# A change to a kernel

A Trainium2 kernel in raw Bass. Each change is traced through the code before it is run; then its result is given, and at the end why.

## The inputs

From the reference program:

~~~python
kernel_name = 'mk_decoder_preln_d1_seqx_r8_82e9e4'
~~~

The reference program's inputs, by name, type and shape:

~~~text
x: float32 [32, 128, 128]
ctx_1024: float32 [32, 128, 128]
L0_attn_W_qk: float32 [128, 1024]
L0_attn_b_qk: float32 [1024]
L0_attn_W_v: float32 [128, 512]
L0_attn_b_v: float32 [512]
L0_attn_W_out: float32 [512, 128]
L0_attn_b_out: float32 [128]
L0_attn_ln_gamma: float32 [128]
L0_attn_ln_beta: float32 [128]
L0_ffn_w1: float32 [512, 128]
L0_ffn_conv_w: float32 [512, 1, 3]
L0_ffn_conv_b: float32 [512]
L0_ffn_w2: float32 [128, 512]
~~~

## The kernel

This version passes the check below. Parts that the changes do not touch are left out, as marked.

~~~python
import concourse.bass as bass
from concourse import mybir
from contextlib import ExitStack
F32 = mybir.dt.float32
F32R = mybir.dt.float32r
BF16 = mybir.dt.bfloat16
ALU = mybir.AluOpType
ACT = mybir.ActivationFunctionType
AX = mybir.AxisListType
def decoder_layer_kernel(nc, x, ctx_in, w_qk, b_qk, w_v, b_v, w_out, b_out, ln_gamma, ln_beta,
                         ffn_w1, conv_w, conv_b, ffn_w2, out):
    B, S, D = x.shape
    P = 128
    HD = w_v.shape[1]
    DH = 64
    NHD = HD // P
    HPH = HD // DH // 2
    CH = ffn_w1.shape[0]
    NC = CH // P
    GB = 4
    NG = B // GB
    N = GB * S
    NHALF = 2 * GB
    BLK = 32
    NBLK = S // BLK
    KR = HPH * NBLK
    DE = DH + 1
    RSQRT2 = 2.0 ** -0.5
    LN_EPS = 1e-5
    DEN_EPS = 1e-8
    LOG_FORGET = -1.1920930376163766e-07
    QMAX = 127.0
    QFLOOR = 1e-5
    ROUND = 1.5 * 2.0 ** 23
    N_WEIGHTS = 9
    POOL_SETUP = 5 + HPH + NBLK
    POOL_IDENT = 2
    SU_DVE_QK, SU_DVE_V, SU_DVE_WABS, SU_DVE_TERN, SU_DVE_ALL = 4, 5, 6, 11, 12
    C_CTX, C_XH2, C_SCORES, C_VALUES, NPC = 1, 2, 3, 4, 5
    Q_XQ, Q_UP, NPQ = 1, (None, 2, None, 3), 3
    D_UP = (1, None, 2, None)
    D_HTR, D_QTR, D_DOWN, NPD = 3, 7, 9, 9
    stack = ExitStack()
    with stack:
        def sb(name, shape, dt=F32):
            return stack.enter_context(nc.sbuf_tensor(name, shape, dt))
        def bank(name):
            return stack.enter_context(nc.psum_tensor(name, [P, 512], F32))
        per = {}
        def sem(name, n=0, at_start=0):
            s = stack.enter_context(nc.semaphore(name))
            per[id(s)] = n, at_start
            return s
# ... lines 54 to 169 left out
        su_dve = sem("su_dve")
        su_act = sem("su_act")
        su_pe = sem("su_pe")
        NPA = 1 + 2 * NHD + GB
# ... lines 174 to 224 left out
        hs_ok = sem("hs_ok", NC)
        am2_ok = sem("am2_ok", GB)
        hq_ok = sem("hq_ok", GB)
        xo_ok = sem("xo_ok", 1)
        stored = sem("stored", 16, 16)
        FIRST_BANKS = (pa, po, pst[1])
        A_QK = {3: 0, 4: 3, 5: 6}, {3: 1, 4: 4, 5: 7}, {3: 2, 4: 5}
        def nth(s, g, n):
            each, at_start = per[id(s)]
            return at_start + each * g + n
        def past(s, g, n):
            value = nth(s, g, n)
            return not isinstance(value, int) or value > 0
        def steps(eng, step, first_a):
            first_a(0)
            step(0, 0, a=True, b=True, c=False, d=False, more=True)
            step(1, 1, a=True, b=True, c=True, d=False, more=True)
            with eng.Fori(0, NG // 2 - 2) as i:
                step(2 + 2 * i, 0, a=True, b=True, c=True, d=True, more=True)
                step(3 + 2 * i, 1, a=True, b=True, c=True, d=True, more=True)
            step(NG - 2, 0, a=True, b=True, c=True, d=True, more=False)
            step(NG - 1, 1, a=False, b=True, c=True, d=True, more=False)
            step(NG, 0, a=False, b=False, c=True, d=True, more=False)
            step(NG + 1, 1, a=False, b=False, c=False, d=True, more=False)
# ... lines 249 to 253 left out
        def _(sp):
            def load_x(g):
                if past(xr_ok, g, 0):
                    sp.wait_ge(xr_ok, nth(xr_ok, g, 0))
                sp.dma_start(xin[:, :, :], x_g[g]).then_inc(x_loaded, 16)
            def load_ctx(g, p):
                if past(pc_filled, g - 1, 0):
                    sp.wait_ge(pc_filled, nth(pc_filled, g - 1, 0))
                sp.dma_start(ctxv[p][:, :, 0:D], ctx_g[g]).then_inc(ctx_loaded[p], 16)
            def store(g):
                sp.wait_ge(xo_ok, nth(xo_ok, g, 1))
                sp.dma_start(out_g[g], xo[:, :, :]).then_inc(stored, 16)
            def step(g, p, a, b, c, d, more):
                if b:
                    load_ctx(g, p)
                if more:
                    load_x(g + 2)
                if d:
                    store(g - 2)
            load_x(0)
            sp.dma_start(wv_raw[:, :], w_v).then_inc(wqkv_in, 16)
            sp.dma_start(wout[:, :, :], w_out.rearrange("(c p) n -> p c n", p=P)).then_inc(w_in, 16)
            sp.dma_start(w1_raw[:, :, :], ffn_w1.rearrange("(c p) d -> p c d", p=P)).then_inc(w_in, 16)
            sp.dma_start(w2_raw[:, :], ffn_w2).then_inc(stored, 16)
            steps(sp, step, lambda g: load_x(g + 1))
            if past(stored, NG, 0):
                sp.wait_ge(stored, nth(stored, NG, 0))
        @block.gpsimd
        def _(pool):
            def link(ins, n):
                ins.then_inc(pool_c, 1)
                pool.wait_ge(pool_c, n)
            nc.gpsimd.memset(half_pow[:, :], -0.5)
            nc.gpsimd.memset(neg_one[:, :], -1.0)
# ... lines 288 to 291 left out
            def power(src, dst):
                return nc.gpsimd.tensor_tensor(dst, src, half_pow[:, :], ALU.pow)
            def stage_a(g, p):
                pool.wait_ge(a_stats, nth(a_stats, g, 1))
                nc.gpsimd.tensor_tensor(a_nm[:, :], a_mv[:, :, 0], neg_one[:, :], ALU.mult)
                nc.gpsimd.tensor_tensor(a_ve[:, :], a_mv[:, :, 1], eps_col[:, :], ALU.add)\
                  .then_inc(a_pool, 1)
                pool.wait_ge(a_pool, nth(a_pool, g, 1))
                if past(xh_ok, g, 0):
                    pool.wait_ge(xh_ok, nth(xh_ok, g, 0))
                power(a_ve[:, :], a_rstd[:, :]).then_inc(a_pool, 1)
                pool.wait_ge(a_pool, nth(a_pool, g, 2))
                nc.gpsimd.tensor_tensor(a_nb[:, :], a_nm[:, :], a_rstd[:, :], ALU.mult).then_inc(a_rstd_ok, 1)
            stage_a(0, 0)
# ... lines 306 to 323 left out
            def carry_wait(n):
                nc.gpsimd.tensor_tensor(pool_pad[:, n:n + 1], half_pow[:, 0:1], half_pow[:, 0:1], ALU.add)
            def stage_a_residual(g, p):
                pool.wait_ge(xh_ok, nth(xh_ok, g, 1))
                carry_wait(GB)
                nc.gpsimd.tensor_scalar(xc[:, :, :], xh[:, :, :], RSQRT2, 1.0, ALU.mult, ALU.mult)\
                  .then_inc(a_pool, 1)
                pool.wait_ge(a_pool, nth(a_pool, g, 3))
                nc.gpsimd.tensor_tensor(xc[:, :, :], xc[:, :, :], xin[:, :, :], ALU.add).then_inc(a_pool, 1)
                pool.wait_ge(a_pool, nth(a_pool, g, 4))
                if past(x1_ok, g - 1, 0):
                    pool.wait_ge(x1_ok, nth(x1_ok, g - 1, 0))
                nc.gpsimd.tensor_tensor(xr[p][:, :, :], xc[:, :, :],
                                        beta_c[:, :].unsqueeze(1).to_broadcast([P, GB, D]), ALU.add)\
                  .then_inc(xr_ok, 1)
            def stage_c_rstd(g, n):
                pool.wait_ge(ln_stats, nth(ln_stats, g, n))
                if n == 1:
                    nc.gpsimd.tensor_tensor(c_nm[:, :], c_mv[:, :, 0], neg_one[:, :], ALU.mult)
                nc.gpsimd.tensor_tensor(c_ve[:, :], c_mv[:, :, 1], eps_col[:, :], ALU.add)\
                  .then_inc(c_pool, 1)
                pool.wait_ge(c_pool, nth(c_pool, g, (1, 4, 5)[n - 1]))
                if n == 1:
                    power(c_ve[:, :], c_rstd[:, :]).then_inc(c_pool, 1)
                    pool.wait_ge(c_pool, nth(c_pool, g, 2))
                    nc.gpsimd.tensor_tensor(c_nb[:, :], c_nm[:, :], c_rstd[:, :], ALU.mult).then_inc(ln_rstd, 1)
                else:
                    power(c_ve[:, :], c_rstd[:, :]).then_inc(ln_rstd, 1)
            def stage_c_residual(g, p):
                pool.wait_ge(yn_ok, nth(yn_ok, g, 1))
                nc.gpsimd.tensor_tensor(yg[:, :, :], yn[:, :, :],
                                        gamma_c[:, :].unsqueeze(1).to_broadcast([P, GB, D]), ALU.mult)\
                  .then_inc(c_pool, 1)
                pool.wait_ge(c_pool, nth(c_pool, g, 3))
                nc.gpsimd.tensor_tensor(x1[:, :, :], yg[:, :, :], xr[p][:, :, :], ALU.add)\
                  .then_inc(x1_ok, 1)
            def stage_c_phi(g, n, dst):
                pool.wait_ge(ph_4_ok, nth(ph_4_ok, g, n))
                nc.gpsimd.tensor_tensor(dst[:, :], ph_4[:, :], ph_u[:, :], ALU.mult).then_inc(phi_ok, 1)
            def stage_d_quant(g, b):
                pool.wait_ge(pd_drained, nth(pd_drained, g, D_HTR + b))
                carry_wait(b)
                nc.gpsimd.tensor_scalar(hq[b][:, :], hr[b % 2][:, :], -ROUND, 1.0, ALU.add, ALU.mult)\
                  .then_inc(hq_ok, 1)
            def step(g, p, a, b, c, d, more):
                if a:
                    stage_a(g + 1, 1 - p)
                if c:
                    stage_c_phi(g - 1, 1, ck)
                    stage_c_rstd(g - 1, 1)
                    stage_c_residual(g - 1, 1 - p)
                if a:
                    stage_a_residual(g + 1, 1 - p)
                if c:
                    stage_c_rstd(g - 1, 2)
                if d:
                    stage_d_quant(g - 2, 0)
                    stage_d_quant(g - 2, 1)
                if c:
                    stage_c_phi(g - 1, 2, cq)
                if d:
                    stage_d_quant(g - 2, 2)
                    stage_d_quant(g - 2, 3)
                if c:
                    stage_c_rstd(g - 1, 3)
            def first_a(g):
                pool.wait_ge(su_dve, SU_DVE_ALL)
                stage_a_residual(g, 0)
            steps(pool, step, first_a)
        @block.scalar
        def _(act):
            act.dma_start(wqk_raw[:, :, :, :], w_qk.rearrange("k (c p w) -> k c p w", p=P, w=2)).then_inc(wqkv_in, 16)
            act.dma_start(bqk[:, :, :], b_qk.rearrange("(c p w) -> p c w", p=P, w=2)).then_inc(w_in, 16)
            act.dma_start(bv[:, :], b_v.rearrange("(c p) -> p c", p=P), allow_slow_non_contiguous=True).then_inc(w_in, 16)
            for r, vec in enumerate((b_out, ln_gamma, ln_beta)):
# ... lines 399 to 401 left out
            def normalise(dst, src, rstd, nb):
                for b in range(GB):
                    last = nc.scalar.activation(dst[:, b, :], src[:, b, :], ACT.Identity, bias=nb[:, b:b + 1],
                                                scale=rstd[:, b:b + 1])
                return last
            def stage_a_norm(g):
                act.wait_ge(a_rstd_ok, nth(a_rstd_ok, g, 1))
                if past(xr_ok, g, 0):
                    act.wait_ge(xr_ok, nth(xr_ok, g, 0))
                if past(pa_filled, g - 1, 1):
                    act.wait_ge(pa_filled, nth(pa_filled, g - 1, 1))
                normalise(xh, xin, a_rstd, a_nb).then_inc(xh_ok, 1)
            def stage_c_out_scale(g):
                act.wait_ge(ln_rstd, nth(ln_rstd, g, 1))
                normalise(yn, yb, c_rstd, c_nb).then_inc(yn_ok, 1)
            def stage_a_hi(g):
                act.wait_ge(pa_filled, nth(pa_filled, g, 1))
                nc.scalar.activation(xt_hi[:, :], pa[:, :], ACT.Copy).then_inc(xt_hi_ok, 1)
            def stage_a_qk(g, p, n, banks=(pa,)):
                c, w = n // 2, n % 2
                act.wait_ge(pa_filled, nth(pa_filled, g, 2 + n))
                nc.scalar.activation((qt, kt)[w][p][:, c, :], banks[n % len(banks)][:, :], ACT.Identity,
                                     bias=bqk[:, c, w:w + 1]).then_inc(pa_drained, 1)
            def stage_a_v(g, p, b, banks=(pa,)):
                act.wait_ge(pa_filled, nth(pa_filled, g, 2 + 2 * NHD + b))
                src = banks[(2 * NHD + b) % len(banks)]
                nc.scalar.activation(v[p][:, b, :, 0:DH], src[:, :].rearrange("p (h d) -> p h d", d=DH),
                                     ACT.Copy).then_inc(pa_drained, 1)
            def stage_b_exp(g, k):
                act.wait_ge(st_shifted, nth(st_shifted, g, k + 1))
                if past(po_filled, g, k - 1):
                    act.wait_ge(po_filled, nth(po_filled, g, k - 1))
                nc.scalar.activation(probs[k % 2][:, :], pst[k % 2][:, :], ACT.Exp,
                                     scale=DH ** -0.5).then_inc(probs_ok, 1)
            def stage_b_ot(g, b):
                act.wait_ge(pot_filled, nth(pot_filled, g, b + 1))
                if past(py_filled, g, b):
                    act.wait_ge(py_filled, nth(py_filled, g, b))
                nc.scalar.activation(ot[:, :, :], pot[:, :].rearrange("p (c s) -> p c s", s=S),
                                     ACT.Copy).then_inc(pot_drained, 1)
            def stage_c_exp(g, n, place):
                act.wait_ge(pc_filled, nth(pc_filled, g, place))
                nc.scalar.activation(ph_r[:, :], pc[:, :], ACT.Relu, scale=-1.0).then_inc(ph_relu, 1)
                act.wait_ge(ph_relu, nth(ph_relu, g, n))
                nc.scalar.activation(ph_e[:, :], ph_r[:, :], ACT.Exp, scale=-1.0).then_inc(ph_exp, 1)
            def stage_c_squares(g, n):
                act.wait_ge(pc_drained, nth(pc_drained, g, (C_CTX, C_XH2)[n - 1]))
                nc.scalar.activation(ph_2[:, :], ph_u[:, :], ACT.Square).then_inc(ph_sq, 1)
                act.wait_ge(ph_sq, nth(ph_sq, g, n))
                if n > 1:
                    act.wait_ge(phi_ok, nth(phi_ok, g, n - 1))
                nc.scalar.activation(ph_4[:, :], ph_2[:, :], ACT.Square).then_inc(ph_4_ok, 1)
            def stage_d_xqt_hi(g):
                act.wait_ge(pq_filled, nth(pq_filled, g, Q_XQ))
                nc.scalar.activation(xqt_hi[:, :], pc[:, :], ACT.Copy).then_inc(xqt_hi_ok, 1)
            def stage_d_conv(g, c):
                if c % 2:
                    act.wait_ge(pq_filled, nth(pq_filled, g, Q_UP[c]))
                else:
                    act.wait_ge(pd_filled, nth(pd_filled, g, D_UP[c]))
                h = (pd, pc)[c % 2]
                nc.scalar.activation(hc[c][:, :, :], h[:, :].rearrange("p (b s) -> p b s", s=S),
                                     ACT.Identity, bias=convb[:, c:c + 1],
                                     scale=convw_m[:, c, 1:2]).then_inc(conv_mid, 1)
            def stage_d_tanh(g, c):
                if c % 2:
                    act.wait_ge(pq_drained, nth(pq_drained, g, Q_UP[c]))
                else:
                    act.wait_ge(pd_drained, nth(pd_drained, g, D_UP[c]))
                if c >= 2:
                    act.wait_ge(hs_ok, nth(hs_ok, g, c - 1))
                nc.scalar.activation(hth[c % 2][:, :, :], hc[c][:, :, :], ACT.Tanh,
                                     scale=0.5).then_inc(tanh_ok, 1)
            def stage_d_round(g, b):
                act.wait_ge(am2_ok, nth(am2_ok, g, b + 1))
                if b >= 2:
                    act.wait_ge(hq_ok, nth(hq_ok, g, b - 1))
                nc.scalar.activation(hr[b % 2][:, :], pd[:, :], ACT.Identity, bias=round_col[:, :],
                                     scale=am2_s[:, b:b + 1]).then_inc(pd_drained, 1)
            def stage_d_hqt(g, pair):
                act.wait_ge(pd_filled, nth(pd_filled, g, D_QTR + pair))
                nc.scalar.activation(hqt[:, 2 * pair:2 * pair + 2, :, :],
                                     pd[:, :].bitcast(BF16).rearrange("p (b c s) -> p b c s", b=2, s=S),
                                     ACT.Copy).then_inc(pd_drained, 1)
            def step(g, p, a, b, c, d, more):
                q = 1 - p
                for k in range(NHALF):
# ... lines 489 to 493 left out
                    if c:
                        if k == 0:
                            stage_c_exp(g - 1, 1, C_CTX)
                        if k == 1:
                            stage_c_squares(g - 1, 1)
                            stage_b_ot(g - 1, GB - 1)
                    if b and k > 1 and k % 2:
                        stage_b_ot(g, k // 2 - 1)
                    if a:
                        if k == 1:
                            stage_a_norm(g + 1)
                        if k == 2:
                            stage_a_hi(g + 1)
                        if k in A_QK[0]:
                            stage_a_qk(g + 1, q, A_QK[0][k])
                        if k >= 6:
                            stage_a_v(g + 1, q, 2 * k - 12)
                    if d:
                        if k == 2:
                            stage_d_conv(g - 2, 0)
                        if k == 3:
                            stage_d_conv(g - 2, 2)
                            stage_d_tanh(g - 2, 1)
                    if c and k == 5:
                        stage_c_exp(g - 1, 2, C_XH2)
                    if b:
                        stage_b_exp(g, k)
                    if a and k in A_QK[1]:
                        stage_a_qk(g + 1, q, A_QK[1][k])
                    if d:
                        if k == 1:
                            stage_d_xqt_hi(g - 2)
                        if k == 2:
                            stage_d_tanh(g - 2, 0)
                            stage_d_conv(g - 2, 1)
                        if k == 3:
                            stage_d_conv(g - 2, 3)
                            if a:
                                stage_a_qk(g + 1, q, A_QK[2][k])
                            stage_d_tanh(g - 2, 2)
                        if k == 4:
                            stage_d_tanh(g - 2, 3)
                        if k == 5:
                            stage_d_round(g - 2, 1)
                        if k == 6:
# ... lines 539 to 541 left out
                            stage_d_hqt(g - 2, 1)
                    if c:
                        if k == 2:
                            stage_c_out_scale(g - 1)
                        if k == 5:
                            stage_c_squares(g - 1, 2)
                    if a:
                        if k in A_QK[2] and not (d and k == 3):
                            stage_a_qk(g + 1, q, A_QK[2][k])
                        if k >= 6:
                            stage_a_v(g + 1, q, 2 * k - 11)
            def first_a(g):
                stage_a_norm(g)
                stage_a_hi(g)
                act.wait_ge(w_in, 16 * N_WEIGHTS)
                for n in range(2 * NHD):
                    stage_a_qk(g, 0, n, FIRST_BANKS)
                act.wait_ge(pool_c, POOL_SETUP)
                nc.scalar.activation(decay_e[:, :], decay[:, :], ACT.Exp, scale=LOG_FORGET).then_inc(su_act, 1)
                for b in range(GB):
                    stage_a_v(g, 0, b, FIRST_BANKS)
            steps(act, step, first_a)
        @block.vector
        def _(dve):
            su = [0]
            def link(ins):
                su[0] += 1
                ins.then_inc(su_dve, 1)
                dve.wait_ge(su_dve, su[0])
            nc.vector.memset(ones_row[:, :], 1.0)
            nc.vector.memset(ones_sq[:, :], 1.0)
# ... lines 573 to 586 left out
            def normalise(dst, src, mv, rstd):
                for b in range(GB):
                    last = nc.vector.tensor_scalar(dst[:, b, :], src[:, b, :], mv[:, b, 0:1], rstd[:, b:b + 1],
                                                   ALU.subtract, ALU.mult)
                return last
            def stage_a_stats(g):
                dve.wait_ge(x_loaded, nth(x_loaded, g, 16))
                if past(xh_ok, g, 0):
                    dve.wait_ge(xh_ok, nth(xh_ok, g, 0))
                norm_stats(xin, a_st, a_mv, a_dve, g, 1).then_inc(a_stats, 1)
            def stage_a_lo(g):
                dve.wait_ge(xt_hi_ok, nth(xt_hi_ok, g, 1))
                nc.vector.tensor_tensor(xt_lo[:, :], pa[:, :], xt_hi[:, :].bitcast(F32), ALU.subtract)\
                  .then_inc(pa_drained, 1)
            def stage_b_max(g, k):
                dve.wait_ge(st_filled, nth(st_filled, g, k + 1))
                if past(pm_filled, g, k):
                    dve.wait_ge(pm_filled, nth(pm_filled, g, k))
                nc.vector.tensor_reduce(rmax[:, :], pst[k % 2][:, :].rearrange("p (n i) -> p n i", i=BLK),
                                        AX.X, ALU.max, apply_transpose=True).then_inc(rmax_ok, 1)
# ... lines 607 to 615 left out
            def stage_b_norm(g, k):
                b, s = k // 2, k % 2
                dve.wait_ge(po_filled, nth(po_filled, g, k + 1))
                o_v = po[:, 0:HPH * DE].rearrange("p (h e) -> p h e", e=DE)
                nc.vector.reciprocal(rden[:, :], o_v[:, :, DH]).then_inc(rden_ok, 1)
                dve.wait_ge(rden_ok, nth(rden_ok, g, k + 1))
                if past(pot_filled, g, b - 1):
                    dve.wait_ge(pot_filled, nth(pot_filled, g, b - 1))
                nc.vector.tensor_tensor(o_sb[b % 2][:, :, s, :], o_v[:, :, 0:DH],
                                        rden[:, :].unsqueeze(2).to_broadcast([P, HPH, DH]), ALU.mult)\
                  .then_inc(po_drained, 1)
            def stage_c_out(g, b):
                if b == 0:
                    if past(yn_ok, g, 0):
                        dve.wait_ge(yn_ok, nth(yn_ok, g, 0))
                dve.wait_ge(py_filled, nth(py_filled, g, b + 1))
                nc.vector.tensor_tensor(yb[:, b, :], pot[:, 0:D], out_bias[:, :], ALU.add)\
                  .then_inc(py_drained, 1)
                dve.wait_ge(py_drained, nth(py_drained, g, b + 1))
                last = nc.vector.bn_stats(y_st[:, b, :], yb[:, b, :])
                if b == GB - 1:
                    last.then_inc(y_stats, 1)
            def stage_c_out_stats(g):
                dve.wait_ge(y_stats, nth(y_stats, g, 1))
                nc.vector.memset(dve_pad[:, :], 0.0)
                for b in range(GB):
                    last = nc.vector.bn_aggr(c_mv[:, b, :], y_st[:, b, :])
                last.then_inc(ln_stats, 1)
            def stage_c_norm2_stats(g):
                dve.wait_ge(x1_ok, nth(x1_ok, g, 1))
                norm_stats(x1, c_st, c_mv, c_dve, g, 1).then_inc(ln_stats, 1)
            def stage_c_norm2(g):
                dve.wait_ge(ln_rstd, nth(ln_rstd, g, 2))
                normalise(xh2, x1, c_mv, c_rstd).then_inc(xh2_ok, 1)
            def stage_c_phi(g, n):
                dve.wait_ge(ph_exp, nth(ph_exp, g, n))
                if past(phi_ok, g, n - 1):
                    dve.wait_ge(phi_ok, nth(phi_ok, g, n - 1))
                nc.vector.scalar_tensor_tensor(ph_u[:, :], pc[:, :], 1.0, ph_e[:, :], ALU.add, ALU.max)\
                  .then_inc(pc_drained, 1)
            def stage_c_decay(g):
                dve.wait_ge(pc_filled, nth(pc_filled, g, C_SCORES))
                nc.vector.tensor_tensor(csc[:, :, :], pc[:, :].rearrange("p (b s) -> p b s", s=S),
                                        decay[:, :].unsqueeze(1).to_broadcast([P, GB, S]), ALU.mult)\
                  .then_inc(pc_drained, 1)
            def stage_c_values(g, p, pair):
                dve.wait_ge(pc_filled, nth(pc_filled, g, C_VALUES + pair))
                o_v = pc[:, 0:2 * (D + 1)].rearrange("p (b e) -> p b e", e=D + 1)
                two = slice(2 * pair, 2 * pair + 2)
                nc.vector.tensor_scalar(cden[:, two], o_v[:, :, D], DEN_EPS, None, ALU.add).then_inc(c_dve, 1)
                dve.wait_ge(c_dve, nth(c_dve, g, 2 + 2 * pair))
                nc.vector.reciprocal(crd[:, two], cden[:, two]).then_inc(c_dve, 1)
                dve.wait_ge(c_dve, nth(c_dve, g, 3 + 2 * pair))
                for j in range(2):
                    b = 2 * pair + j
                    last = nc.vector.scalar_tensor_tensor(x2[p][:, b, :], o_v[:, j, 0:D], crd[:, b:b + 1],
                                                          x1[:, b, :], ALU.mult, ALU.add)
                last.then_inc(pc_drained, 1)
            def stage_c_norm3_stats(g, p):
                dve.wait_ge(pc_drained, nth(pc_drained, g, C_VALUES + 1))
                norm_stats(x2[p], c_st, c_mv, c_dve, g, 6).then_inc(ln_stats, 1)
# ... lines 677 to 687 left out
            def stage_d_quant(g):
                dve.wait_ge(d_dve, nth(d_dve, g, 4))
                for b in range(GB):
                    last = nc.vector.tensor_scalar(xq[:, b, :], xq[:, b, :], am_s[:, b:b + 1], ROUND,
                                                   ALU.mult, ALU.add)
                last.then_inc(d_dve, 1)
                dve.wait_ge(d_dve, nth(d_dve, g, 5))
                for b in range(GB):
                    last = nc.vector.tensor_scalar(xq[:, b, :], xq[:, b, :], ROUND, am_a[:, b:b + 1],
                                                   ALU.subtract, ALU.mult)
                last.then_inc(xq_ok, 1)
            def stage_d_lo(g):
                dve.wait_ge(xqt_hi_ok, nth(xqt_hi_ok, g, 1))
                nc.vector.tensor_tensor(xqt_lo[:, :], pc[:, :], xqt_hi[:, :].bitcast(F32), ALU.subtract)\
                  .then_inc(pq_drained, 1)
            def stage_d_conv(g, c):
                dve.wait_ge(conv_mid, nth(conv_mid, g, c + 1))
                h_v = (pd, pc)[c % 2][:, :].rearrange("p (b s) -> p b s", s=S)
                t = hc[c]
                nc.vector.scalar_tensor_tensor(t[:, :, 1:S], h_v[:, :, 0:S - 1], convw_m[:, c, 0:1],
                                               t[:, :, 1:S], ALU.mult, ALU.add).then_inc(d_conv, 1)
                dve.wait_ge(d_conv, nth(d_conv, g, c + 1))
                nc.vector.scalar_tensor_tensor(t[:, :, 0:S - 1], h_v[:, :, 1:S], convw_m[:, c, 2:3],
                                               t[:, :, 0:S - 1], ALU.mult, ALU.add)\
                  .then_inc(pq_drained if c % 2 else pd_drained, 1)
            def stage_d_silu(g, c):
                dve.wait_ge(tanh_ok, nth(tanh_ok, g, c + 1))
                nc.vector.scalar_tensor_tensor(hs[:, c, :].rearrange("p (b s) -> p b s", s=S),
                                               hth[c % 2][:, :, :], 1.0, hc[c][:, :, :], ALU.add, ALU.mult)\
                  .then_inc(hs_ok, 1)
# ... lines 718 to 737 left out
            def step(g, p, a, b, c, d, more):
                q = 1 - p
                for k in range(NHALF):
# ... lines 741 to 757 left out
                    if c:
# ... lines 759 to 762 left out
                            stage_c_out_stats(g - 1)
                        if k == 7:
                            stage_c_values(g - 1, q, 0)
                    if b and k in (4, 6):
                        stage_c_out(g, k // 2 - 2)
                    if a:
                        if k == 0:
                            stage_a_stats(g + 1)
                    if b and k + 1 < NHALF:
                        stage_b_max(g, k + 1)
                    if a and k + 1 == NHALF:
                        stage_b_max(g + 1, 0)
                    if c:
                        if k == 0:
                            stage_c_phi(g - 1, 1)
                    if a and k == 2:
                        stage_a_lo(g + 1)
                    if d:
                        if k == 2:
                            stage_d_conv(g - 2, 0)
                        if k == 3:
                            stage_d_conv(g - 2, 2)
                            stage_d_silu(g - 2, 1)
# ... lines 786 to 792 left out
                        if k == 5:
                            stage_c_phi(g - 1, 2)
                        if k == 6:
                            stage_c_decay(g - 1)
                        if k == 7:
                            stage_c_values(g - 1, q, 1)
                    if k == 0 and c:
                        stage_b_norm(g - 1, NHALF - 1)
                    if k > 0 and b:
                        stage_b_norm(g, k - 1)
                    if c:
                        if k == 3:
                            stage_c_norm2_stats(g - 1)
# ... lines 806 to 814 left out
            def first_a(g):
                stage_a_stats(g)
                dve.wait_ge(wqkv_in, 32)
                wqk_v = wqk_raw[:, :, :, :].rearrange("k c p w -> k w c p")
                for w in range(2):
                    last = nc.vector.tensor_copy(wqk_hi[:, w, :, :], wqk_v[:, w, :, :])
                link(last)
                stage_a_lo(g)
                link(nc.vector.tensor_copy(wv_hi[:, :], wv_raw[:, :]))
                for w in range(2):
                    last = nc.vector.tensor_tensor(wqk_lo[:, w, :, :], wqk_v[:, w, :, :],
                                                   wqk_hi[:, w, :, :].bitcast(F32), ALU.subtract)
                link(last)
                assert su[0] == SU_DVE_QK
                link(nc.vector.tensor_tensor(wv_lo[:, :], wv_raw[:, :], wv_hi[:, :].bitcast(F32), ALU.subtract))
                assert su[0] == SU_DVE_V
                dve.wait_ge(w_in, 16 * N_WEIGHTS)
                dve.wait_ge(stored, nth(stored, 0, 0))
                nc.vector.tensor_copy(bv_cols[:, :, :], bv[:, :].unsqueeze(2).to_broadcast([P, NHD, P]))
                nc.vector.tensor_reduce(wabs[:, 0:1], w1_raw[:, :, :], AX.XY, ALU.add, apply_absolute_value=True)
                link(nc.vector.tensor_reduce(wabs[:, 1:2], w2_raw[:, :], AX.X, ALU.add, apply_absolute_value=True))
                assert su[0] == SU_DVE_WABS
                dve.wait_ge(pool_c, POOL_SETUP)
                nc.vector.tensor_copy(ident_b[:, :], ident[:, :])
                nc.vector.tensor_copy(head_sel[:, :, :], head_sel_f[:, :, :])
                dve.wait_ge(su_pe, 1)
                nc.vector.tensor_copy(out_bias[:, :], pot[:, 0:D])
                nc.vector.tensor_scalar(gamma_c[:, :], pot[:, D:2 * D], RSQRT2, None, ALU.mult)
                nc.vector.tensor_scalar(beta_c[:, :], pot[:, 2 * D:3 * D], RSQRT2, None, ALU.mult)
                link(nc.vector.tensor_scalar(wmean[:, :], pot[:, 3 * D:3 * D + 2], 1.0 / (CH * D), QFLOOR,
                                             ALU.mult, ALU.max))
                link(nc.vector.reciprocal(wscale[:, :], wmean[:, :]))
                nc.vector.tensor_scalar(convw_m[:, :, :], convw[:, :, :], wmean[:, 0:1], None, ALU.mult)
                nc.vector.tensor_scalar(w1_r[:, :, :], w1_raw[:, :, :], wscale[:, 0:1], ROUND, ALU.mult, ALU.add)
                link(nc.vector.tensor_scalar(w2_r[:, :], w2_raw[:, :], wscale[:, 1:2], ROUND, ALU.mult, ALU.add))
                nc.vector.tensor_scalar(w1_r[:, :, :], w1_r[:, :, :], -ROUND, 1.0, ALU.add, ALU.min)
                link(nc.vector.tensor_scalar(w2_r[:, :], w2_r[:, :], -ROUND, 1.0, ALU.add, ALU.min))
                nc.vector.tensor_scalar(w1_r[:, :, :], w1_r[:, :, :], -1.0, None, ALU.max)
                link(nc.vector.tensor_scalar(w2_r[:, :], w2_r[:, :], -1.0, None, ALU.max))
                assert su[0] == SU_DVE_TERN
                stage_b_max(g, 0)
                dve.wait_ge(su_act, 1)
                nc.vector.tensor_tensor(decay[:, :], decay_e[:, :], tri[:, :], ALU.mult)
                dve.wait_ge(su_pe, 2)
                nc.vector.tensor_copy(w1t[:, :], pc[:, :]).then_inc(pq_drained, 1)
                link(nc.vector.tensor_copy(w2t[:, :, :], pd[:, :].rearrange("p (c n) -> p c n", n=D)))
                assert su[0] == SU_DVE_ALL
            steps(dve, step, first_a)
        @block.tensor
        def _(pe):
            mm = nc.tensor.matmul
            def product(dst, pairs):
                for j, (a, b) in enumerate(pairs):
                    last = mm(dst, a, b, start=(j == 0), stop=(j == len(pairs) - 1))
                return last
            def transposes(dst, srcs, idn):
                for j, src in enumerate(srcs):
                    last = nc.tensor.transpose(dst[:, j * P:(j + 1) * P], src, idn[:, :])
                return last
            def stage_a_transpose(g):
                pe.wait_ge(xh_ok, nth(xh_ok, g, 1))
                if past(pa_drained, g, 0):
                    pe.wait_ge(pa_drained, nth(pa_drained, g, 0))
                transposes(pa, [xh[:, b, :] for b in range(GB)], ident).then_inc(pa_filled, 1)
            def stage_a_qk(g, n, banks=(pa,)):
                c, w = n // 2, n % 2
                pe.wait_ge(pa_drained, nth(pa_drained, g, max(1, 2 + n - len(banks))))
                hi, lo = wqk_hi[:, w, c, :], wqk_lo[:, w, c, :]
                product(banks[n % len(banks)][:, :], [(hi, xt_hi[:, :]), (lo, xt_hi[:, :]), (hi, xt_lo[:, :])]).then_inc(pa_filled, 1)
            def stage_a_v(g, b, banks=(pa,)):
                n = 2 * NHD + b
                pe.wait_ge(pa_drained, nth(pa_drained, g, 2 + n - len(banks)))
                hi, lo = (t[:, b * S:(b + 1) * S] for t in (xt_hi, xt_lo))
                product(banks[n % len(banks)][:, :], [(hi, wv_hi[:, :]), (lo, wv_hi[:, :]), (hi, wv_lo[:, :])]).then_inc(pa_filled, 1)
            def stage_b_scores(g, p, k):
                b, s = k // 2, k % 2
                rows, tok = slice(DH * s, DH * s + DH), slice(b * S, b * S + S)
                if k == 0:
                    pe.wait_ge(pa_drained, nth(pa_drained, g, 1 + 2 * NHD))
                if past(probs_ok, g, k - 1):
                    pe.wait_ge(probs_ok, nth(probs_ok, g, k - 1))
                for h in range(HPH):
                    last = mm(pst[s][:, h * S:(h + 1) * S], kt[p][rows, h, tok], qt[p][rows, h, tok],
                              start=(h == 0), stop=False, skip_group_check=True)
                last.then_inc(st_filled, 1)
            def stage_b_maxima(g, k):
                pe.wait_ge(rmax_ok, nth(rmax_ok, g, k + 1))
                if past(pm_drained, g, k):
                    pe.wait_ge(pm_drained, nth(pm_drained, g, k))
                nc.tensor.transpose(pm[0:KR, 0:P], rmax[:, :], ident[:, :]).then_inc(pm_filled, 1)
            def stage_b_shift(g, k):
                pe.wait_ge(shift_ok, nth(shift_ok, g, k + 1))
                for h in range(HPH):
                    last = mm(pst[k % 2][:, h * S:(h + 1) * S], head_sel[:, h, :],
                              shift[:, :, :].rearrange("r n i -> r (n i)"),
                              start=False, stop=True, skip_group_check=True)
                last.then_inc(st_shifted, 1)
            def stage_b_values(g, p, k):
                b, s = k // 2, k % 2
                if k == 0:
                    pe.wait_ge(pa_drained, nth(pa_drained, g, NPA))
                pe.wait_ge(probs_ok, nth(probs_ok, g, k + 1))
                if past(po_drained, g, k):
                    pe.wait_ge(po_drained, nth(po_drained, g, k))
                for h in range(HPH):
                    last = mm(po[:, h * DE:(h + 1) * DE], probs[s][:, h * S:(h + 1) * S],
                              v[p][:, b, 2 * h + s, :], start=True, stop=True)
                last.then_inc(po_filled, 1)
            def stage_b_transpose(g, b):
                pe.wait_ge(po_drained, nth(po_drained, g, 2 * b + 2))
                if past(py_drained, g, b):
                    pe.wait_ge(py_drained, nth(py_drained, g, b))
                transposes(pot, [o_sb[b % 2][:, c, :, :].rearrange("p s d -> p (s d)") for c in range(NHD)],
                           ident).then_inc(pot_filled, 1)
            def stage_b_project(g, b):
                pe.wait_ge(pot_drained, nth(pot_drained, g, b + 1))
                product(pot[:, 0:D], [(ot[:, c, :], wout[:, c, :]) for c in range(NHD)]).then_inc(py_filled, 1)
            def stage_c_ctx_transpose(g, p):
                pe.wait_ge(ctx_loaded[p], nth(ctx_loaded[p], g, 16))
                if past(pc_drained, g, 0):
                    pe.wait_ge(pc_drained, nth(pc_drained, g, 0))
                transposes(pc, [ctxv[p][:, b, 0:D] for b in range(GB)], ident).then_inc(pc_filled, 1)
            def stage_c_xh2_transpose(g, d):
                pe.wait_ge(xh2_ok, nth(xh2_ok, g, 1))
                pe.wait_ge(pc_drained, nth(pc_drained, g, C_CTX))
                if d:
                    pe.wait_ge(pq_drained, nth(pq_drained, g - 1, NPQ))
                transposes(pc, [xh2[:, b, :] for b in range(GB)], ident).then_inc(pc_filled, 1)
            def stage_c_scores(g):
                pe.wait_ge(phi_ok, nth(phi_ok, g, 2))
                pe.wait_ge(pc_drained, nth(pc_drained, g, C_XH2))
                for b in range(GB):
                    tok = slice(b * S, b * S + S)
                    last = mm(pc[:, tok], ck[:, tok], cq[:, tok], start=True, stop=True)
                last.then_inc(pc_filled, 1)
            def stage_c_values(g, p, pair):
                pe.wait_ge(pc_drained, nth(pc_drained, g, C_SCORES + pair))
                for j in range(2):
                    b = 2 * pair + j
                    last = mm(pc[:, j * (D + 1):(j + 1) * (D + 1)], csc[:, b, :], ctxv[p][:, b, :],
                              start=True, stop=True)
                last.then_inc(pc_filled, 1)
            def stage_d_xq_transpose(g, c):
                pe.wait_ge(xq_ok, nth(xq_ok, g, 1))
                if c:
                    pe.wait_ge(pc_drained, nth(pc_drained, g + 1, C_CTX))
                else:
                    pe.wait_ge(pc_drained, nth(pc_drained, g, NPC))
                transposes(pc, [xq[:, b, :] for b in range(GB)], ident).then_inc(pq_filled, 1)
# ... lines 964 to 974 left out
            def stage_d_hidden_transpose(g, b):
                if b == 0:
                    pe.wait_ge(hs_ok, nth(hs_ok, g, NC))
                pe.wait_ge(pd_drained, nth(pd_drained, g, D_HTR + b - 1))
                transposes(pd, [hs[:, c, b * S:(b + 1) * S] for c in range(NC)], ident).then_inc(pd_filled, 1)
            def stage_d_quant_transpose(g, pair):
                pe.wait_ge(hq_ok, nth(hq_ok, g, 2 * pair + 2))
                pe.wait_ge(pd_drained, nth(pd_drained, g, D_QTR + pair - 1))
                transposes(pd[:, :].bitcast(BF16),
                           [hq[b][:, c * P:(c + 1) * P] for b in (2 * pair, 2 * pair + 1) for c in range(NC)],
                           ident_b).then_inc(pd_filled, 1)
            def stage_d_down(g):
                pe.wait_ge(pd_drained, nth(pd_drained, g, D_DOWN - 1))
                for b in range(GB):
                    for c in range(NC):
                        last = mm(pd[:, b * D:(b + 1) * D], hqt[:, b, c, :], w2t[:, c, :],
                                  start=(c == 0), stop=(c == NC - 1))
                last.then_inc(pd_filled, 1)
            def step(g, p, a, b, c, d, more):
                q = 1 - p
                for k in range(NHALF):
                    if b:
                        stage_b_maxima(g, k)
                        if k + 1 < NHALF:
                            stage_b_scores(g, p, k + 1)
                    if a and k + 1 == NHALF:
                        stage_b_scores(g + 1, q, 0)
                    if a:
                        if k == 2:
                            stage_a_transpose(g + 1)
                        if k in A_QK[0]:
                            stage_a_qk(g + 1, A_QK[0][k])
                        if k >= 6:
                            stage_a_v(g + 1, 2 * k - 12)
                    if k == 1 and c:
                        stage_b_transpose(g - 1, GB - 1)
                    if k > 1 and k % 2 and b:
                        stage_b_transpose(g, k // 2 - 1)
                    if c:
                        if k == 0:
# ... lines 1015 to 1032 left out
                    if b:
                        stage_b_shift(g, k)
                    if k == 0 and c:
                        stage_b_values(g - 1, q, NHALF - 1)
                    if k > 0 and b:
                        stage_b_values(g, p, k - 1)
                    if a and k in A_QK[1]:
                        stage_a_qk(g + 1, A_QK[1][k])
                    if k == 1 and c:
                        stage_b_project(g - 1, GB - 1)
                    if k > 1 and k % 2 and b:
                        stage_b_project(g, k // 2 - 1)
                    if d:
                        if k == 1:
# ... lines 1047 to 1049 left out
                        if k == 3:
                            stage_d_up(g - 2, 3)
                        if k == 5:
                            stage_d_hidden_transpose(g - 2, 2)
                        if k == 7:
                            stage_d_down(g - 2)
                    if a:
                        if k in A_QK[2]:
                            stage_a_qk(g + 1, A_QK[2][k])
                        if k >= 6:
                            stage_a_v(g + 1, 2 * k - 11)
                    if c and k == 6:
                        stage_c_values(g - 1, q, 0)
                    if d:
                        if k == 4:
                            stage_d_hidden_transpose(g - 2, 0)
                        if k == 6:
                            stage_d_quant_transpose(g - 2, 0)
            def first_a(g):
                pe.wait_ge(pool_c, POOL_IDENT)
                stage_a_transpose(g)
                pe.wait_ge(su_dve, SU_DVE_QK)
                for n in range(2 * NHD):
                    stage_a_qk(g, n, FIRST_BANKS)
                pe.wait_ge(su_dve, SU_DVE_WABS)
                for c in range(NHD):
                    mm(pot[:, 0:D], bv_cols[:, c, :], wout[:, c, :], start=(c == 0), stop=False)
                mm(pot[:, 0:D], ones_row[:, :], row_vecs[0:1, 0, :], start=False, stop=True)
                mm(pot[:, D:2 * D], ones_row[:, :], row_vecs[0:1, 1, :], start=True, stop=True)
                mm(pot[:, 2 * D:3 * D], ones_row[:, :], row_vecs[0:1, 2, :], start=True, stop=True)
                mm(pot[:, 3 * D:3 * D + 2], ones_sq[:, :], wabs[:, :], start=True, stop=True).then_inc(su_pe, 1)
                for b in range(GB):
                    stage_a_v(g, b, FIRST_BANKS)
                stage_b_scores(g, 0, 0)
                pe.wait_ge(su_dve, SU_DVE_TERN)
                for c in range(NC):
                    nc.tensor.transpose(pc[:, c * P:(c + 1) * P], w1_r[:, c, :], ident[:, :])
                for c in range(NC):
                    last = nc.tensor.transpose(pd[:, c * P:(c + 1) * P], w2_r[:, c * P:(c + 1) * P], ident[:, :])
                last.then_inc(su_pe, 1)
                pe.wait_ge(pa_drained, nth(pa_drained, g, NPA))
            steps(pe, step, first_a)
_INS = ['x', 'ctx_1024', 'L0_attn_W_qk', 'L0_attn_b_qk', 'L0_attn_W_v', 'L0_attn_b_v', 'L0_attn_W_out',
        'L0_attn_b_out', 'L0_attn_ln_gamma', 'L0_attn_ln_beta', 'L0_ffn_w1', 'L0_ffn_conv_w',
        'L0_ffn_conv_b', 'L0_ffn_w2']
_OUTS = [((32, 128, 128), 'float32')]
def kernel(**inputs):
# ... lines 1097 to 1102 left out
    for name in _INS:
        a = _np.ascontiguousarray(inputs[name])
        arrays[f"in_{name}_dram"] = a
        args.append(nc.dram_tensor(f"in_{name}_dram", a.shape, _mybir.dt.from_np(a.dtype), kind="ExternalInput").ap())
    for i, (shape, dtype) in enumerate(_OUTS):
        dt = _mybir.dt.from_np(_np.dtype(dtype))
        args.append(nc.dram_tensor(f"out_{i}_dram", shape, dt, kind="ExternalOutput").ap())
# ... lines 1110 to 1113 left out
~~~

## The check

Each version is built for the chip and then run in the instruction-level simulator with its race detector on. The run must end, and the outputs must be finite and agree with the reference within bounds. A version can fail by a data race, a semaphore race, a deadlock, NaN or inf, wrong values, a read of memory that it has not written, or a refusal by the build. The simulator fills memory that was never written with NaN and refuses most reads of bytes that still belong to an earlier tile.

## Change 1, to the kernel above

~~~diff
--- before.py
+++ after.py
@@ -228,7 +228,9 @@
         xo_ok = sem("xo_ok", 1)
         stored = sem("stored", 16, 16)
         FIRST_BANKS = (pa, po, pst[1])
-        A_QK = {3: 0, 4: 3, 5: 6}, {3: 1, 4: 4, 5: 7}, {3: 2, 4: 5}
+        def a_product(k, place):
+            n = 2 * k + place - 3
+            return n if 0 <= n < 2 * NHD + GB else None
         def nth(s, g, n):
             each, at_start = per[id(s)]
             return at_start + each * g + n
@@ -366,8 +368,6 @@
                 nc.gpsimd.tensor_scalar(hq[b][:, :], hr[b % 2][:, :], -ROUND, 1.0, ALU.add, ALU.mult)\
                   .then_inc(hq_ok, 1)
             def step(g, p, a, b, c, d, more):
-                if a:
-                    stage_a(g + 1, 1 - p)
                 if c:
                     stage_c_phi(g - 1, 1, ck)
                     stage_c_rstd(g - 1, 1)
@@ -384,11 +384,14 @@
                 if d:
                     stage_d_quant(g - 2, 2)
                     stage_d_quant(g - 2, 3)
+                if more:
+                    stage_a(g + 2, p)
                 if c:
                     stage_c_rstd(g - 1, 3)
             def first_a(g):
                 pool.wait_ge(su_dve, SU_DVE_ALL)
                 stage_a_residual(g, 0)
+                stage_a(g + 1, 1)
             steps(pool, step, first_a)
         @block.scalar
         def _(act):
@@ -422,6 +425,11 @@
                 act.wait_ge(pa_filled, nth(pa_filled, g, 2 + n))
                 nc.scalar.activation((qt, kt)[w][p][:, c, :], banks[n % len(banks)][:, :], ACT.Identity,
                                      bias=bqk[:, c, w:w + 1]).then_inc(pa_drained, 1)
+            def stage_a(g, p, n):
+                if n is not None and n < 2 * NHD:
+                    stage_a_qk(g, p, n)
+                elif n is not None:
+                    stage_a_v(g, p, n - 2 * NHD)
             def stage_a_v(g, p, b, banks=(pa,)):
                 act.wait_ge(pa_filled, nth(pa_filled, g, 2 + 2 * NHD + b))
                 src = banks[(2 * NHD + b) % len(banks)]
@@ -500,14 +508,9 @@
                     if b and k > 1 and k % 2:
                         stage_b_ot(g, k // 2 - 1)
                     if a:
-                        if k == 1:
+                        if k == 0:
                             stage_a_norm(g + 1)
-                        if k == 2:
-                            stage_a_hi(g + 1)
-                        if k in A_QK[0]:
-                            stage_a_qk(g + 1, q, A_QK[0][k])
-                        if k >= 6:
-                            stage_a_v(g + 1, q, 2 * k - 12)
+                        stage_a(g + 1, q, a_product(k, 0))
                     if d:
                         if k == 2:
                             stage_d_conv(g - 2, 0)
@@ -518,8 +521,10 @@
                         stage_c_exp(g - 1, 2, C_XH2)
                     if b:
                         stage_b_exp(g, k)
-                    if a and k in A_QK[1]:
-                        stage_a_qk(g + 1, q, A_QK[1][k])
+                    if a:
+                        if k == 0:
+                            stage_a_hi(g + 1)
+                        stage_a(g + 1, q, a_product(k, 1))
                     if d:
                         if k == 1:
                             stage_d_xqt_hi(g - 2)
@@ -528,8 +533,6 @@
                             stage_d_conv(g - 2, 1)
                         if k == 3:
                             stage_d_conv(g - 2, 3)
-                            if a:
-                                stage_a_qk(g + 1, q, A_QK[2][k])
                             stage_d_tanh(g - 2, 2)
                         if k == 4:
                             stage_d_tanh(g - 2, 3)
@@ -545,11 +548,6 @@
                             stage_c_out_scale(g - 1)
                         if k == 5:
                             stage_c_squares(g - 1, 2)
-                    if a:
-                        if k in A_QK[2] and not (d and k == 3):
-                            stage_a_qk(g + 1, q, A_QK[2][k])
-                        if k >= 6:
-                            stage_a_v(g + 1, q, 2 * k - 11)
             def first_a(g):
                 stage_a_norm(g)
                 stage_a_hi(g)
@@ -766,8 +764,8 @@
                     if b and k in (4, 6):
                         stage_c_out(g, k // 2 - 2)
                     if a:
-                        if k == 0:
-                            stage_a_stats(g + 1)
+                        if k == 1:
+                            stage_a_lo(g + 1)
                     if b and k + 1 < NHALF:
                         stage_b_max(g, k + 1)
                     if a and k + 1 == NHALF:
@@ -775,8 +773,6 @@
                     if c:
                         if k == 0:
                             stage_c_phi(g - 1, 1)
-                    if a and k == 2:
-                        stage_a_lo(g + 1)
                     if d:
                         if k == 2:
                             stage_d_conv(g - 2, 0)
@@ -796,6 +792,8 @@
                             stage_c_decay(g - 1)
                         if k == 7:
                             stage_c_values(g - 1, q, 1)
+                    if more and k == 5:
+                        stage_a_stats(g + 2)
                     if k == 0 and c:
                         stage_b_norm(g - 1, NHALF - 1)
                     if k > 0 and b:
@@ -828,6 +826,7 @@
                 assert su[0] == SU_DVE_QK
                 link(nc.vector.tensor_tensor(wv_lo[:, :], wv_raw[:, :], wv_hi[:, :].bitcast(F32), ALU.subtract))
                 assert su[0] == SU_DVE_V
+                stage_a_stats(g + 1)
                 dve.wait_ge(w_in, 16 * N_WEIGHTS)
                 dve.wait_ge(stored, nth(stored, 0, 0))
                 nc.vector.tensor_copy(bv_cols[:, :, :], bv[:, :].unsqueeze(2).to_broadcast([P, NHD, P]))
@@ -881,6 +880,11 @@
                 pe.wait_ge(pa_drained, nth(pa_drained, g, max(1, 2 + n - len(banks))))
                 hi, lo = wqk_hi[:, w, c, :], wqk_lo[:, w, c, :]
                 product(banks[n % len(banks)][:, :], [(hi, xt_hi[:, :]), (lo, xt_hi[:, :]), (hi, xt_lo[:, :])]).then_inc(pa_filled, 1)
+            def stage_a(g, n):
+                if n is not None and n < 2 * NHD:
+                    stage_a_qk(g, n)
+                elif n is not None:
+                    stage_a_v(g, n - 2 * NHD)
             def stage_a_v(g, b, banks=(pa,)):
                 n = 2 * NHD + b
                 pe.wait_ge(pa_drained, nth(pa_drained, g, 2 + n - len(banks)))
@@ -1000,12 +1004,7 @@
                     if a and k + 1 == NHALF:
                         stage_b_scores(g + 1, q, 0)
                     if a:
-                        if k == 2:
-                            stage_a_transpose(g + 1)
-                        if k in A_QK[0]:
-                            stage_a_qk(g + 1, A_QK[0][k])
-                        if k >= 6:
-                            stage_a_v(g + 1, 2 * k - 12)
+                        stage_a(g + 1, a_product(k, 0))
                     if k == 1 and c:
                         stage_b_transpose(g - 1, GB - 1)
                     if k > 1 and k % 2 and b:
@@ -1036,8 +1035,10 @@
                         stage_b_values(g - 1, q, NHALF - 1)
                     if k > 0 and b:
                         stage_b_values(g, p, k - 1)
-                    if a and k in A_QK[1]:
-                        stage_a_qk(g + 1, A_QK[1][k])
+                    if a:
+                        if k == 0:
+                            stage_a_transpose(g + 1)
+                        stage_a(g + 1, a_product(k, 1))
                     if k == 1 and c:
                         stage_b_project(g - 1, GB - 1)
                     if k > 1 and k % 2 and b:
@@ -1053,11 +1054,6 @@
                             stage_d_hidden_transpose(g - 2, 2)
                         if k == 7:
                             stage_d_down(g - 2)
-                    if a:
-                        if k in A_QK[2]:
-                            stage_a_qk(g + 1, A_QK[2][k])
-                        if k >= 6:
-                            stage_a_v(g + 1, 2 * k - 11)
                     if c and k == 6:
                         stage_c_values(g - 1, q, 0)
                     if d:
~~~

### Trace

1. Diff, hunk by hunk.
- The `A_QK` table becomes `a_product(k, place)`, with n = 2k + place - 3, valid for 0..11.
- Pool `step`: `stage_a(g + 1, 1 - p)` leaves the top. `if more: stage_a(g + 2, p)` goes in before `stage_c_rstd(g - 1, 3)`. This touches a_stats, a_pool, a_nm, a_ve, a_rstd, a_nb, a_rstd_ok.
- Pool `first_a`: `stage_a(g + 1, 1)` is added after the residual.
- ACT: a `stage_a` dispatcher is added. `stage_a_norm` moves from k=1 to k=0 and `stage_a_hi` from k=2 to k=0 after the exp; the QK and V drains of `pa` go by `a_product`.
- DVE: `stage_a_lo` moves to k=1, before `stage_b_max`. `stage_a_stats(g + 1)` at k=0 becomes `stage_a_stats(g + 2)` at k=5 under `more`.
- DVE `first_a`: `stage_a_stats(g + 1)` is added right after `assert su[0] == SU_DVE_V`.
- PE: a dispatcher is added, the transpose moves to k=0 after shift and values, and the products go by `a_product`.

2. Does `a_product` cover each product once? With HD/P = NHD = 4 (the old table ran 0..7) and GB = 4, valid n is 0..11. At k=0 the results are -3 and -2, so none. At k=1 place 0 gives -1 (none) and place 1 gives 0. At k=2 they are 1 and 2, at k=5 they are 7 and 8, at k=6 they are 9 and 10, and at k=7 they are 11 and 12, the last None. All twelve come in order, and with the low part they make NPA = 1 + 8 + 4 = 13 drains.

3. Do PE and ACT alternate over the single bank `pa`? PE `stage_a_qk` waits `nth(pa_drained, g, max(1, 2 + n - 1))`, that is 1+n, and ACT waits `pa_filled` at 2+n. PE place 0 of trip k needs the drain ACT makes after exp(k-1). PE place 1, after shift(k), needs the drain ACT makes before exp(k). Neither needs an instruction behind itself. `stage_b_scores(g + 1, q, 0)` at PE k=7 needs 9 drains, the last being n=7 drained at k=5. Closed by those counts.

4. Do the slots qt/kt/v[q] collide with group g-1? The last read of v[q] is `stage_b_values(g - 1, q, NHALF - 1)` at PE k=0. The first V write comes after `pa_filled` for n=8 at k=5. The tensor engine page of the Trainium skill states that MATMULs start and complete in program order, so the later `pa_filled` covers the earlier values read. The scores of g-1 ended in the previous step, so qt/kt are free as well.

5. Can `stage_a_norm(g + 1)` at ACT k=0 run in the steady loop? It waits `a_rstd_ok`, now made by Pool in step g-1, also `xr_ok` to g+1, made by the residual of g in step g-1, and `pa_filled` for the transpose of g. All are earlier. `stage_a_hi` at k=0 follows exp(g,0), and PE has issued shift(0) before its transpose. No loop appears on the printed lines.

6. At PE k=1, product 0 waits for `stage_a_lo` at DVE k=1 and stands ahead of `stage_b_project(g - 1, 3)`. Could DVE wait first on something behind product 0? The position of `stage_c_out(g - 1, 3)` and of `stage_d_lo` lies in left-out lines of `step`, so that question stays open and carries no verdict.

7. Steady state of the new stats at DVE k=5, step g. `stage_a_stats(g + 2)` waits `x_loaded` for g+2. SP `load_x(g + 2)` in step g waits `xr_ok` at g+2, made by the Pool's `stage_a_residual(g + 1)`, which precedes `stage_a(g + 2)` in the same Pool step. That residual needs norm(g+1) from ACT k=0 and x1 of g-1. The order holds, because nothing there waits on DVE k=5.

8. Now the prologue with g=0. DVE's added `stage_a_stats(g + 1)` is stage_a_stats(1), and its first line is `dve.wait_ge(x_loaded, nth(x_loaded, g, 16))`. A load adds 16 per group, so with no start offset the value is 32: the second load must have landed. Who issues that load? SP, through `steps(sp, step, lambda g: load_x(g + 1))`, so load_x(1).

9. `load_x(1)` runs `if past(xr_ok, g, 0): sp.wait_ge(xr_ok, nth(xr_ok, g, 0))`. The declaration of xr_ok is left out, but the printed use is one `.then_inc(xr_ok, 1)` per group in `stage_a_residual`; the value for g=1 is then 1, and the wait is needed because `xin` has one buffer. The load therefore needs residual(0).

10. Where is residual(0)? Pool `first_a` has `pool.wait_ge(su_dve, SU_DVE_ALL)` and then `stage_a_residual(g, 0)`. SU_DVE_ALL is 12. Could su_dve reach 12 before stats(1)? DVE's `link` count at the insertion point is asserted: `assert su[0] == SU_DVE_V`, which is 5. The remaining links (wabs 6, ternary weights to 11, w2t 12) all stand after the new call on the DVE queue. The last is followed by `assert su[0] == SU_DVE_ALL`.

11. The ring is: DVE at count 5 waits for x_loaded 32; SP's load_x(1) waits for xr_ok 1; Pool's residual(0) waits for su_dve 12; su_dve 6..12 are behind DVE's wait. Can another instruction break it? `stage_a_residual` is printed in two places only, `first_a` and `step` (for g+1), and Pool reaches neither before the wait. x_loaded is printed as incremented only by `load_x`. The residual also truly needs `beta_c`, which DVE writes later in `first_a`, so that wait is no spare one.

12. In the version before, the first stats after group 0 was `stage_a_stats(g + 1)` inside step 0 at k=0, past all twelve links, so Pool could free `xin`. The move took the call ahead of the event its load rests on. A second wait in the call, `xh_ok` at 1, is satisfiable (norm(0) on ACT) and does not matter.

13. Weighing: the ring of steps 8 to 11 is met on every schedule during setup, before any loop trip, so no value or race of a loop trip can show first. The open question of step 6 would come later and is of the same kind. The forecast is a hang in the prologue, with DVE, SP and Pool waiting on each other.

Verdict before the run: it deadlocks (chance of passing: 3 in 100).

### Result

The version deadlocked.

~~~text
DeadlockException: Deadlock detected!
simulate(): machine quiescent with 44 timeline(s) still parked — deadlock:
  core 0 I-1637: parked on SemWait { wait: SyncWait { sync_type: semaphore, id: 106, ant_name: Some("x_loaded"), wait_mode: sem_ge_imm, wait_value: Some(32), wait_reg: None }, receive_overhead_ns: 11 }
  core 0 I-196: parked on SemWait { wait: SyncWait { sync_type: semaphore, id: 103, ant_name: Some("su_dve"), wait_mode: sem_ge_imm, wait_value: Some(12), wait_reg: None }, receive_overhead_ns: 8 }
  core 0 I-3592: parked on SemWait { wait: SyncWait { sync_type: semaphore, id: 103, ant_name: Some("su_dve"), wait_mode: sem_ge_imm, wait_value: Some(6), wait_reg: None }, receive_overhead_ns: 29 }
  core 0 I-58: parked on SemWait { wait: SyncWait { sync_type: semaphore, id: 110, ant_name: Some("xr_ok"), wait_mode: sem_ge_imm, wait_value: Some(1), wait_reg: None }, receive_overhead_ns: 0 }
[cut]
~~~

## Trying a fix

Steps 8 to 11 found it. I-1637 on `x_loaded` 32 is DVE's `stage_a_stats(g + 1)`; I-58 on `xr_ok` 1 is `load_x(1)`; I-196 on `su_dve` 12 matches Pool's `first_a`. The call must follow the twelfth link. The message is cut after four waits.

~~~diff
--- before.py
+++ after.py
@@ -827,5 +827,4 @@
                 link(nc.vector.tensor_tensor(wv_lo[:, :], wv_raw[:, :], wv_hi[:, :].bitcast(F32), ALU.subtract))
                 assert su[0] == SU_DVE_V
-                stage_a_stats(g + 1)
                 dve.wait_ge(w_in, 16 * N_WEIGHTS)
                 dve.wait_ge(stored, nth(stored, 0, 0))
@@ -859,4 +858,5 @@
                 link(nc.vector.tensor_copy(w2t[:, :, :], pd[:, :].rearrange("p (c n) -> p c n", n=D)))
                 assert su[0] == SU_DVE_ALL
+                stage_a_stats(g + 1)
             steps(dve, step, first_a)
         @block.tensor
~~~

After the twelfth link, Pool runs `stage_a_residual(0)`, SP loads group 1, and DVE's statistics release Pool's `stage_a(1)` and the first loop trip. The order of `a_pool` stays residual, then statistics. The remaining risk is step 6: product 0 stands before `stage_b_project(g - 1, GB - 1)`. If a left-out line puts `stage_c_out` for that batch before `stage_a_lo` at k=1, a second ring appears; the printed cadence makes k=2 likely. Chance of passing: 84 in 100.

The patched version passed the check.

The run confirms that the ring is gone and that neither step 6 nor anything later stopped the simulator; the patched version was not run on a chip. The patch cures the fault and gives up only the early start of group 1's statistics during DVE's setup. "The call must follow the twelfth link" holds only while Pool waits for `SU_DVE_ALL`: the residual needs `beta_c`, written before link 7. The k=2 reading guessed at left-out lines.

## Why change 1 failed

The rule comes from the code: each engine's stream runs its waits in order, and no increment to `su_dve` comes from elsewhere in the printed lines, so DVE may wait only for work that rests on links already made. Before the change the loop position protected this wait. A chip would hang as well; the Trainium skill's page on hangs names an unsatisfiable set of semaphore waits as a cause. Not run on a chip.

The trace in hindsight. The forecast was right. Steps 8 to 11 decided it and hold. The declaration of `xr_ok` is left out, as step 9 says; the parked wait value settles it. Step 6 rested on left-out lines of `step`; the patched version leaves the k=1 order alone and passed, which settles that this order does not stop the simulator. The steady placement in step 7 stays in the patched version too.

To carry over. When a wait is moved earlier into a setup sequence on one engine, follow who makes its increment through every other engine's waits, and check that none needs a later count from the same setup sequence.
